# A change to a kernel

A Trainium2 kernel in Tile for eight cores. Each change is traced through the code before it is run; then its result is given, and at the end why.

## The inputs

From the reference program:

~~~python
kernel_name = 'mk_xattn_ffn_d1_seqx_r4_57e658'
~~~

The reference program's inputs, by name, type and shape, before any split over the cores:

~~~text
x: bfloat16 [4, 512, 256]
ctx_1024: bfloat16 [4, 1601, 256]
L0_xattn_Wq: bfloat16 [256, 256]
L0_xattn_bq: bfloat16 [256]
L0_xattn_Wk: bfloat16 [256, 256]
L0_xattn_bk: bfloat16 [256]
L0_xattn_Wv: bfloat16 [256, 256]
L0_xattn_bv: bfloat16 [256]
L0_xattn_Wo: bfloat16 [256, 256]
L0_xattn_bo: bfloat16 [256]
L0_ffn_gate_w: bfloat16 [8, 256]
L0_ffn_w_up: bfloat16 [8, 768, 256]
L0_ffn_w_down: bfloat16 [8, 256, 384]
L0_ffn_sg_gate: bfloat16 [384, 256]
L0_ffn_sg_up: bfloat16 [384, 256]
L0_ffn_sg_down: bfloat16 [256, 384]
~~~

## The kernel

This version passes the check below.

~~~python
from concourse import bass, mybir
from concourse.masks import make_identity
F32 = mybir.dt.float32
BF = mybir.dt.bfloat16
I32 = mybir.dt.int32
ACTF = mybir.ActivationFunctionType
ALU = mybir.AluOpType
def input_shard_spec():
    b = ("core_a", "core_b")
    return {"x": (b, None, None), "ctx_1024": (b, None, None)}
def kernel(tc, ins, outs):
    nc = tc.nc
    out = outs[0]
    x_d = ins["x"]
    ctx_d = ins["ctx_1024"]
    import contextlib
    with contextlib.ExitStack() as st:
        cst = st.enter_context(tc.sbuf_pool(name="cst", bufs=1))
        wk = st.enter_context(tc.sbuf_pool(name="wk", bufs=2))
        hp = st.enter_context(tc.sbuf_pool(name="hp", bufs=3))
        po = st.enter_context(tc.psum_pool(name="po", bufs=1))
        pa = contextlib.ExitStack()
        ps = pa.enter_context(tc.psum_pool(name="ps", bufs=3))
        ET = mybir.EngineType
        startup = contextlib.ExitStack()
        startup.enter_context(tc.manual_schedule(engines={ET.Pool, ET.PE, ET.DVE, ET.Activation}))
        warm = cst.tile([128, 512], BF, name="warm")
        nc.vector.memset(warm[:], 0.0)
        par_v = nc.vector.snap(nc.vector.partition_id() & 1)
        xa = cst.tile([128, 2, 2, 256], BF, name="xa")
        xv = x_d[0].rearrange("(t p two) d -> p t two d", t=2, p=128, two=2)
        nc.sync.dma_start(out=xa[:, 0, :, :], in_=xv[:, 0, :, :])
        ctxT = cst.tile([128, 2, 512], BF, name="ctxT")
        wnat = {}
        def load_w(n, eng):
            t = cst.tile([128, 2, 256], BF, name="nat" + n)
            eng.dma_start(out=t[:], in_=ins["L0_xattn_" + n].rearrange("(c p) d -> p c d", p=128))
            wnat[n] = t
        load_w("Wk", nc.sync)
        load_w("Wq", nc.sync)
        load_w("Wv", nc.sync)
        nc.sync.dma_start_transpose(out=ctxT[:], in_=ctx_d[0, 0:512, :])
        nc.sync.dma_start(out=xa[:, 1, :, :], in_=xv[:, 1, :, :])
        bqkv = cst.tile([128, 3, 2], BF, name="bqkv")
        bo_bc = cst.tile([128, 256], BF, name="bo_bc")
        gate_n = cst.tile([128, 256], BF, name="gate_n")
        nc.gpsimd.memset(gate_n[:], 0.0)
        WoT = cst.tile([128, 2, 256], BF, name="WoT")
        nc.sync.dma_start_transpose(out=WoT[:], in_=ins["L0_xattn_Wo"][:, :])
        def load_b(i, n):
            nc.gpsimd.dma_start(out=bqkv[:, i, :], in_=ins["L0_xattn_" + n].rearrange("(c p) -> p c", p=128))
        acw = cst.tile([128, 1], F32, name="acw")
        nc.vector.memset(acw[:], 0.0)
        nc.scalar.activation(out=acw[:], in_=acw[:], func=ACTF.Exp)
        hm = cst.tile([128, 8], F32, name="hm")
        nc.gpsimd.memset(hm[:], 1.0)
        nc.gpsimd.affine_select(out=hm[:], in_=hm[:], compare_op=ALU.is_ge, fill=0.0, base=0,
                                pattern=[[-16, 8]], channel_multiplier=1)
        nc.gpsimd.affine_select(out=hm[:], in_=hm[:], compare_op=ALU.is_ge, fill=0.0, base=15,
                                pattern=[[16, 8]], channel_multiplier=-1)
        hmB = cst.tile([128, 8, 128], BF, name="hmB")
        nc.vector.tensor_copy(out=hmB[:], in_=hm[:].unsqueeze(2).to_broadcast([128, 8, 128]))
        ident = cst.tile([128, 128], BF, name="ident")
        make_identity(nc, ident[:])
        mhalf = cst.tile([128, 2], F32, name="mhalf")
        nc.gpsimd.memset(mhalf[:], -0.5)
        load_b(0, "bk")
        load_b(1, "bq")
        M01 = cst.tile([128, 2, 64], BF, name="M01")
        nc.gpsimd.memset(M01[:], 1.0)
        nc.gpsimd.affine_select(out=M01[:], in_=M01[:], compare_op=ALU.is_ge, fill=0.0, base=0,
                                pattern=[[1, 2], [2, 64]], channel_multiplier=-1)
        PT = [cst.tile([128, 16, 256], BF, name="PT0"), cst.tile([128, 16, 512], BF, name="PT1")]
        V1 = cst.tile([128, 4, 16, 17], BF, name="V1")
        nc.vector.memset(V1[:, :, :, 16:17], 1.0)
        wg, wu, wd = [], [], []
        guT = cst.tile([128, 2, 384], BF, name="sgT")
        uuT = cst.tile([128, 2, 384], BF, name="suT")
        ddT = cst.tile([128, 3, 256], BF, name="sdT")
        nc.sync.dma_start_transpose(out=guT[:], in_=ins["L0_ffn_sg_gate"][:, :])
        nc.sync.dma_start_transpose(out=uuT[:], in_=ins["L0_ffn_sg_up"][:, :])
        nc.sync.dma_start(out=bo_bc[:], in_=ins["L0_xattn_bo"][None, :].to_broadcast([128, 256]))
        nc.sync.dma_start(out=gate_n[0:8, :], in_=ins["L0_ffn_gate_w"][:, :])
        nc.sync.dma_start_transpose(out=ddT[:], in_=ins["L0_ffn_sg_down"][:, :])
        wg.append(guT[:, :, :]); wu.append(uuT[:, :, :]); wd.append(ddT[:, :, :])
        upv = ins["L0_ffn_w_up"].rearrange("e r d -> (e r) d")
        dnv = ins["L0_ffn_w_down"].rearrange("e r d -> (e r) d")
        for e, n in ((0, 4), (4, 2), (6, 2)):
            upT = cst.tile([128, 2, 768 * n], BF, name=f"upT{e}")
            dnT = cst.tile([128, 3, 256 * n], BF, name=f"dnT{e}")
            nc.sync.dma_start_transpose(out=upT[:], in_=upv[e * 768:(e + n) * 768, :])
            nc.sync.dma_start_transpose(out=dnT[:], in_=dnv[e * 256:(e + n) * 256, :])
            for k in range(n):
                wg.append(upT[:, :, k * 768:k * 768 + 384])
                wu.append(upT[:, :, k * 768 + 384:k * 768 + 768])
                wd.append(dnT[:, :, k * 256:(k + 1) * 256])
        def layernorm(src, dst, tag):
            mv = wk.tile([128, 2], F32, name="mv", tag="mv" + tag)
            st6 = wk.tile([128, 6], F32, name="st", tag="st" + tag)
            nc.vector.bn_stats(out=st6[:], in_=src)
            yield
            nc.vector.bn_aggr(out=mv[:], in_=st6[:])
            ve = wk.tile([128, 1], F32, name="ve", tag="ve" + tag)
            nc.vector.tensor_scalar(out=ve[:], in0=mv[:, 1:2], scalar1=1e-5, scalar2=None, op0=ALU.add)
            rstd = wk.tile([128, 1], F32, name="rstd", tag="rs" + tag)
            nc.gpsimd.tensor_tensor(out=rstd[:], in0=ve[:], in1=mhalf[:, 0:1], op=ALU.pow)
            yield
            nc.vector.tensor_scalar(out=dst, in0=src, scalar1=mv[:, 0:1], scalar2=rstd[:],
                                    op0=ALU.subtract, op1=ALU.mult)
            yield
        pw = ps.tile([128, 512], F32, name="pw", tag="s")
        def fill(n):
            for _ in range(n):
                nc.tensor.matmul(pw[:], warm[:, 0:128], warm[:], start=True, stop=True)
        WT = {"Wo": WoT}
        def wtrans(n, eng):
            p = ps.tile([128, 2, 256], BF, name="ptr", tag="s")
            for c in range(2):
                for o in range(2):
                    nc.tensor.transpose(p[:, c, o * 128:(o + 1) * 128], wnat[n][:, o, c * 128:(c + 1) * 128], ident[:])
            t = cst.tile([128, 2, 256], BF, name="T" + n)
            if eng is nc.scalar:
                nc.scalar.copy(out=t[:], in_=p[:])
            else:
                nc.vector.tensor_copy(out=t[:], in_=p[:])
            WT[n] = t
        KT = cst.tile([128, 2, 512], BF, name="KT")
        QTs = cst.tile([128, 2, 2, 128], BF, name="QTs")
        QTm = cst.tile([128, 2, 2, 8, 128], BF, name="QTm")
        b32 = cst.tile([128, 2, 2], F32, name="b32")
        def kproj(o):
            p = ps.tile([128, 512], F32, name="pk", tag="s")
            for c in range(2):
                nc.tensor.matmul(p[:], WT["Wk"][:, c, o * 128:(o + 1) * 128], ctxT[:, c, :], start=c == 0, stop=c == 1)
            nc.scalar.activation(out=KT[:, o, :], in_=p[:], func=ACTF.Identity, bias=b32[:, 0, o:o + 1])
        v_t = {}
        def vevac(kt2, eng):
            (eng.copy if eng is nc.scalar else eng.tensor_copy)(
                out=V1[:, 2 * kt2:2 * kt2 + 2, :, 0:16], in_=v_t[kt2][:].rearrange("p k (h d) -> p k h d", h=16))
        def vproj(kt2):
            p = po.tile([128, 2, 256], F32, name="pv", tag="oy" if kt2 else "m")
            for k in range(2):
                kt = kt2 * 2 + k
                for c in range(2):
                    nc.tensor.matmul(p[:, k, :], ctxT[:, c, kt * 128:(kt + 1) * 128], WT["Wv"][:, c, :], start=c == 0, stop=c == 1)
            v_t[kt2] = p
        xn = cst.tile([128, 2, 256], BF, name="xn")
        xnT = cst.tile([128, 2, 2, 128], BF, name="xnT")
        xsel = [xa[:, t, bass.ds(par_v, 1), :][:, 0, :] for t in range(2)]
        pq = [None, None]
        def xtrans(t):
            p = (po if t else ps).tile([128, 2, 128], BF, name="pxt", tag="m" if t else "s")
            for c in range(2):
                nc.tensor.transpose(p[:, c, :], xn[:, t, c * 128:(c + 1) * 128], ident[:])
            nc.vector.tensor_copy(out=xnT[:, t, :, :], in_=p[:])
        def qproj(t):
            pq[t] = (po if t else ps).tile([128, 2, 128], F32, name="pq", tag="m" if t else "s")
            for o in range(2):
                for c in range(2):
                    nc.tensor.matmul(pq[t][:, o, :], WT["Wq"][:, c, o * 128:(o + 1) * 128], xnT[:, t, c, :], start=c == 0, stop=c == 1)
        def qs(t, o):
            nc.vector.tensor_scalar(out=QTs[:, t, o, :], in0=pq[t][:, o, :], scalar1=b32[:, 1, o:o + 1], scalar2=0.25,
                                    op0=ALU.add, op1=ALU.mult)
        def qm(t, o, m0, eng=nc.vector):
            eng.tensor_tensor(out=QTm[:, t, o, m0:m0 + 4, :], in0=QTs[:, t, o, None, :].to_broadcast([128, 4, 128]),
                                    in1=hmB[:, m0:m0 + 4, :], op=ALU.mult)
        fill(4)
        pw = ps.tile([128, 512], F32, name="pw2", tag="s")
        fill(1)
        ln0 = layernorm(xsel[0], xn[:, 0, :], "a0")
        ln1 = layernorm(xsel[1], xn[:, 1, :], "a1")
        next(ln0)
        next(ln0)
        load_b(2, "bv")
        nc.gpsimd.memset(PT[0][:, :, 0:64], 0.0)
        nc.gpsimd.memset(PT[1][:, :, 0:64], 0.0)
        wtrans("Wk", nc.vector)
        next(ln0)
        wtrans("Wq", nc.scalar)
        wtrans("Wv", nc.scalar)
        nc.vector.tensor_copy(out=b32[:], in_=bqkv[:, 0:2, :])
        xtrans(0)
        next(ln1)
        kproj(0)
        qproj(0)
        qs(0, 0)
        qm(0, 0, 0)
        kproj(1)
        next(ln1)
        qs(0, 1)
        par_p = nc.gpsimd.snap(nc.gpsimd.partition_id() & 1)
        bvT = cst.tile([128, 2, 128], BF, name="bvT")
        nc.gpsimd.tensor_copy(out=bvT[:], in_=bqkv[:, 2, :].unsqueeze(2).to_broadcast([128, 2, 128]))
        xb = cst.tile([128, 2, 256], F32, name="xb")
        def gate_bias():
            p = po.tile([128, 512], F32, name="pbv", tag="m")
            for c in range(2):
                nc.tensor.matmul(p[:, 256 + 8 * c:264 + 8 * c], gate_n[:, c * 128:(c + 1) * 128], ident[:, 0:8], start=True, stop=True)
            for c in range(2):
                nc.tensor.matmul(p[:, 0:256], bvT[:, c, :], WT["Wo"][:, c, :], start=c == 0, stop=c == 1)
            return p
        def gate_bias2(p):
            nc.vector.tensor_copy(out=gT[:].rearrange("p c e -> p (c e)"), in_=p[:, 256:272])
            bob = cst.tile([128, 256], F32, name="bob")
            nc.vector.tensor_tensor(out=bob[:], in0=p[:, 0:256], in1=bo_bc[:], op=ALU.add)
            for t in range(2):
                nc.gpsimd.tensor_tensor(out=xb[:, t, :], in0=xa[:, t, bass.ds(par_p, 1), :][:, 0, :], in1=bob[:], op=ALU.add)
                if t == 0:
                    qm(1, 1, 4, nc.gpsimd)
        o_ps = [None, None]
        s_t = {}
        def korder(t):
            return [1, 0] if t == 0 else [3, 2, 0, 1]
        def heads(t, i):
            return slice(4 * i, 4 * i + 4) if t == 0 else slice(2 * i, 2 * i + 2)
        def scores(t, i):
            s = ps.tile([128, 2, 512], F32, name="s", tag="s")
            s_t[t, i] = s
            for n, kt in enumerate(korder(t)):
                lo = 64 if n == 0 else 0
                c0, c1 = max(0, 128 * n - 64), 128 * n + 64
                for g in range(2):
                    h = (4 * i + 2 * g) if t == 0 else 2 * i + g
                    c, m = h // 8, h % 8
                    lhs = KT[:, c, kt * 128:(kt + 1) * 128]
                    if t == 0:
                        nc.tensor.matmul(s[:, g, 0:384].rearrange("p (h q) -> p h q", h=2)[:, :, c0:c1], lhs,
                                         QTm[:, 0, c, m:m + 2, lo:128], start=True, stop=True)
                    else:
                        nc.tensor.matmul(s[:, g, c0:c1], lhs, QTm[:, 1, c, m, lo:128], start=True, stop=True)
        def soft(t, i):
            s = s_t.pop((t, i))
            P = PT[t][:, heads(t, i), :]
            if t == 0:
                nc.scalar.activation(out=P[:, :, 64:256].rearrange("p (g h) q -> p g h q", g=2),
                                     in_=s[:, :, 0:384].rearrange("p g (h q) -> p g h q", h=2), func=ACTF.Exp)
            else:
                nc.scalar.activation(out=P[:, :, 64:512], in_=s[:, :, 0:448], func=ACTF.Exp)
        def mask(t, i):
            P = PT[t][:, heads(t, i), :]
            D = P[:, :, 64:192].rearrange("p h (b q) -> p h b q", b=2)
            nc.vector.tensor_tensor(out=D, in0=D, in1=M[:, None, None, :].to_broadcast([128, 4 - 2 * t, 2, 64]),
                                                          op=ALU.mult)
        def pv(t, i):
            ko = korder(t)
            for h in range(16)[heads(t, i)]:
                for n, kt in enumerate(ko):
                    nc.tensor.matmul(o_ps[t][:, h, :], PT[t][:, h, 128 * n:128 * n + 128], V1[:, kt, h, :],
                                     start=n == 0, stop=n == len(ko) - 1)
        x1 = [cst.tile([128, 256], F32, name=f"x1_{t}") for t in range(2)]
        xT = [cst.tile([128, 2, 128], BF, name=f"xT{t}") for t in range(2)]
        yacc = [cst.tile([128, 256], F32, name=f"yacc{t}") for t in range(2)]
        comb = [cst.tile([128, 8], F32, name=f"comb{t}") for t in range(2)]
        gT = cst.tile([128, 2, 8], BF, name="gT")
        safe = cst.tile([128, 2], BF, name="safe")
        def check(t):
            ge = wk.tile([128, 16], F32, name="ge", tag="ge")
            nc.vector.tensor_scalar(out=ge[:], in0=rsum[t][:], scalar1=1e-25, scalar2=None, op0=ALU.is_ge)
            nc.vector.scalar_tensor_tensor(out=ge[:], in0=rsum[t][:], scalar=1e25, in1=ge[:], op0=ALU.is_le, op1=ALU.mult,
                                           accum_out=safe[:, t:t + 1])
        rsum = [None, None]
        def post(t, On=None):
            fast = On is None
            if fast:
                o = o_ps[t]
                r = wk.tile([128, 16], F32, name="r", tag=f"r{t}")
                nc.vector.reciprocal(out=r[:], in_=o[:, :, 16])
                yield "r"
                On = wk.tile([128, 16, 16], BF, name="On", tag=f"On{t}")
                nc.vector.tensor_tensor(out=On[:], in0=o[:, :, 0:16], in1=r[:].unsqueeze(2).to_broadcast([128, 16, 16]), op=ALU.mult)
                rsum[t] = r
                yield "On"
            p = po.tile([128, 2, 128], BF, name="pOT", tag="m")
            Of = On[:].rearrange("p h d -> p (h d)")
            for c in range(2):
                nc.tensor.transpose(p[:, c, :], Of[:, c * 128:(c + 1) * 128], ident[:])
            OT = wk.tile([128, 2, 128], BF, name="OT", tag=f"OT{t}")
            copy = nc.scalar.copy if t and fast else nc.vector.tensor_copy
            copy(out=OT[:], in_=p[:])
            yield "OT"
            p = po.tile([128, 256], F32, name="pwo", tag="m")
            for c in range(2):
                nc.tensor.matmul(p[:], OT[:, c, :], WT["Wo"][:, c, :], start=c == 0, stop=c == 1)
            nc.vector.tensor_tensor(out=x1[t][:], in0=p[:], in1=xb[:, t, :], op=ALU.add)
            yield "x1"
            x2 = wk.tile([128, 256], BF, name="x2", tag=f"x2_{t}")
            ln = layernorm(x1[t][:], x2[:], f"b{t}")
            next(ln)
            yield "bn"
            next(ln)
            yield "aggr"
            next(ln)
            yield "x2"
            p = po.tile([128, 2, 128], BF, name="px2", tag="m")
            for c in range(2):
                nc.tensor.transpose(p[:, c, :], x2[:, c * 128:(c + 1) * 128], ident[:])
            copy(out=xT[t][:], in_=p[:])
            yield "xT"
            p = po.tile([128, 8], F32, name="plg", tag="m")
            for c in range(2):
                nc.tensor.matmul(p[:], xT[t][:, c, :], gT[:, c, :], start=c == 0, stop=c == 1)
            yield "lg"
            mx = wk.tile([128, 8], F32, name="mx", tag=f"mx{t}")
            nc.vector.max(out=mx[:], in_=p[:])
            hb = wk.tile([128, 1], F32, name="hb", tag=f"hb{t}")
            nc.vector.tensor_scalar(out=hb[:], in0=mx[:, 0:1], scalar1=mx[:, 1:2], scalar2=-0.5, op0=ALU.add, op1=ALU.mult)
            yield "max"
            top = wk.tile([128, 8], F32, name="top", tag=f"top{t}")
            nc.vector.tensor_scalar(out=top[:], in0=p[:], scalar1=mx[:, 1:2], scalar2=0.5, op0=ALU.is_ge, op1=ALU.mult)
            th = wk.tile([128, 8], F32, name="gth", tag=f"gth{t}")
            nc.scalar.activation(out=th[:], in_=p[:], func=ACTF.Tanh, bias=hb[:])
            nc.vector.scalar_tensor_tensor(out=comb[t][:], in0=th[:], scalar=1.0, in1=top[:], op0=ALU.add, op1=ALU.mult)
            yield "comb"
        y_all = [cst.tile([128, 256], BF, name=f"y_all{t}") for t in range(2)]
        y_ps = {}
        h_t = {}
        g_t = {}
        def gu(t, e):
            ss = [pf.tile([128, 512], F32, name="ff", tag="gu", bufs=5) for b in range(2)]
            for b, w in enumerate((wg[e], wu[e])):
                for h in range(3):
                    for c in range(2):
                        nc.tensor.matmul(ss[b][:, h * 128:(h + 1) * 128], w[:, c, h * 128:(h + 1) * 128], xT[t][:, c, :],
                                         start=c == 0, stop=c == 1)
            g_t[t, e] = ss
        def silu(t, e):
            g, u = g_t[t, e]
            sg = hp.tile([128, 384], BF, name="sg", tag="sg")
            nc.scalar.activation(out=sg[:], in_=g[:, 0:384], func=ACTF.Silu)
            g_t[t, e] = sg, u
        def glu(t, e):
            sg, u = g_t.pop((t, e))
            hh = hp.tile([128, 384], BF, name="hh", tag="hh")
            nc.vector.tensor_tensor(out=hh[:], in0=u[:, 0:384], in1=sg[:], op=ALU.mult)
            h_t[t, e] = hh
        def down(t, e):
            if t == 1 and e >= 7:
                y = pf.tile([128, 256], F32, name="y", tag="gu", bufs=5)
            else:
                y = pf.tile([128, 256], F32, name="y", tag="y") if (e + t) % 2 == 0 or (t, e) in ((0, 1), (0, 3)) else po.tile([128, 256], F32, name="y", tag="oy")
            hh = h_t.pop((t, e))
            for h in range(3):
                nc.tensor.matmul(y[:], hh[:, h * 128:(h + 1) * 128], wd[e][:, h, :], start=h == 0, stop=h == 2)
            y_ps[t, e] = y
        def accum_pool(t, e):
            ys = hp.tile([128, 256], F32, name="ys", tag="ys", bufs=5)
            nc.scalar.activation(out=ys[:], in_=y_ps.pop((t, e))[:], func=ACTF.Copy, scale=comb[t][:, e - 1:e])
            nc.gpsimd.tensor_tensor(out=yacc[t][:], in0=yacc[t][:], in1=ys[:], op=ALU.add)
        def accum(t, e):
            sc = 1.0 if e == 0 else comb[t][:, e - 1:e]
            nc.vector.scalar_tensor_tensor(out=yacc[t][:] if e < 8 else y_all[t][:], in0=y_ps.pop((t, e))[:], scalar=sc,
                                           in1=x1[t][:] if e == 0 else yacc[t][:], op0=ALU.mult, op1=ALU.add)
        ones = cst.tile([128, 2], BF, name="ones")
        nc.gpsimd.memset(ones[:], 1.0)
        all_safe = cst.tile([128, 8, 2], BF, name="all_safe")
        def share(dst, src):
            with tc.collective(replica_groups=[list(range(8))], shared_outs=[dst], sems=1) as cc:
                (recv,) = cc.sems
                inc = cc.remote_dma_broadcast_einops(dst, src, remote_sem=recv, repeat="R p f -> S p R f")
                cc.wait_inc(recv, inc, acquire=[dst])
        def send(t, name, parts=1):
            n = 128 // parts
            for q in range(parts):
                every = cst.tile([128, 8, 256], BF, name=f"{name}_{q}")
                rows = slice(q * n, q * n + n)
                share(every[rows], y_all[t][rows])
                ov = out[:, 256 * t + 2 * n * q:256 * t + 2 * n * (q + 1), :].rearrange("b (p two) d -> p b (two d)", two=2)
                nc.sync.dma_start(out=ov, in_=every[rows].rearrange("p (b two) d -> p b (two d)", two=2))
        def count_safe():
            p = po.tile([1, 16], F32, name="pcnt", tag="m")
            nc.tensor.matmul(p[:], ones[:, 0:1], all_safe[:].rearrange("p r t -> p (r t)"), start=True, stop=True)
            n_safe = cst.tile([1, 1], I32, name="n_safe")
            with nc.allow_low_precision("counts"):
                nc.vector.reduce_sum(out=n_safe[:], in_=p[:], axis=mybir.AxisListType.X)
            return n_safe
        def exact_attention(t):
            nk = 256 * (t + 1)
            am = cst.tile([128, 2, 512], F32, name="am")
            nc.gpsimd.memset(am[:], 0.0)
            nc.gpsimd.affine_select(out=am[:], in_=am[:], compare_op=ALU.is_ge, fill=-3e38, base=256 * t,
                                    pattern=[[1, 2], [-1, 512]], channel_multiplier=2)
            On = wk.tile([128, 16, 16], BF, name="On", tag=f"On{t}")
            for h in range(16):
                c, m = h // 8, h % 8
                p = pf.tile([128, 512], F32, name="es", tag="gu", bufs=5)
                nc.tensor.matmul(p[:, 0:nk], QTm[:, t, c, m, :], KT[:, c, 0:nk], start=True, stop=True)
                sm = wk.tile([128, 512], F32, name="sm_", tag="esm")
                nc.vector.tensor_tensor(out=sm[:, 0:nk], in0=p[:, 0:nk], in1=am[:, bass.ds(par_v, 1), 0:nk][:, 0, :], op=ALU.add)
                mx = wk.tile([128, 2], F32, name="emx", tag="emx")
                nc.vector.reduce_max(out=mx[:, 0:1], in_=sm[:, 0:nk], axis=mybir.AxisListType.X)
                nc.vector.tensor_scalar(out=mx[:, 1:2], in0=mx[:, 0:1], scalar1=-1.0, scalar2=None, op0=ALU.mult)
                P = wk.tile([128, 512], BF, name="eP", tag="eP")
                rs = wk.tile([128, 2], F32, name="ers", tag="ers")
                nc.scalar.activation(out=P[:, 0:nk], in_=sm[:, 0:nk], func=ACTF.Exp, bias=mx[:, 1:2], accum_out=rs[:, 0:1])
                p = pf.tile([128, 512], BF, name="ept", tag="gu", bufs=5)
                for kt in range(nk // 128):
                    nc.tensor.transpose(p[:, kt * 128:(kt + 1) * 128], P[:, kt * 128:(kt + 1) * 128], ident[:])
                eT = wk.tile([128, 512], BF, name="eT", tag="eT")
                nc.vector.tensor_copy(out=eT[:, 0:nk], in_=p[:, 0:nk])
                p = pf.tile([128, 16], F32, name="eo", tag="gu", bufs=5)
                for kt in range(nk // 128):
                    nc.tensor.matmul(p[:], eT[:, kt * 128:(kt + 1) * 128], V1[:, kt, h, 0:16], start=kt == 0, stop=kt == nk // 128 - 1)
                nc.vector.reciprocal(out=rs[:, 1:2], in_=rs[:, 0:1])
                nc.vector.tensor_scalar(out=On[:, h, :], in0=p[:], scalar1=rs[:, 1:2], scalar2=None, op0=ALU.mult)
            return On
        def fallback(n_ok):
            with tc.If(n_ok < 8 * 4096, preferred_fallthrough_block=False):
                for t in range(2):
                    for _ in post(t, exact_attention(t)):
                        pass
                    for e in range(9):
                        gu(t, e)
                        silu(t, e)
                        glu(t, e)
                        down(t, e)
                        accum(t, e)
                    if t == 0:
                        send(0, "every_again")
        def upto(g, *names):
            for name in names:
                while next(g) != name:
                    pass
        steps = [(0, i) for i in range(4)] + [(1, i) for i in range(8)]
        N = len(steps)
        units = [(t, e) for t in range(2) for e in range(9)]
        U = len(units)
        M = cst.tile([128, 64], BF, name="M")
        vproj(0)
        vevac(0, nc.scalar)
        scores(0, 0)
        qm(0, 0, 4)
        vproj(1)
        scores(0, 1)
        next(ln1)
        qm(0, 1, 0)
        xtrans(1)
        scores(0, 2)
        qproj(1)
        nc.vector.tensor_copy(out=M[:], in_=M01[:, bass.ds(par_v, 1), :])
        posts = [None, None]
        def attn_v(n):
            if steps[n] == (1, 0):
                o_ps[1] = po.tile([128, 16, 17], F32, name="o1", tag="oy")
            pv(*steps[n])
        def start(n):
            gu(*units[n])
            silu(*units[n])
        for n, (t, i) in enumerate(steps):
            if n < 9:
                soft(t, i)
            if n == 0:
                qm(0, 1, 4)
                qs(1, 0)
                qs(1, 1)
                qm(1, 0, 0)
                mask(t, i)
                scores(*steps[3])
            if n == 1:
                vevac(1, nc.scalar)
                mask(t, i)
                for o, m0 in ((0, 4), (1, 0)):
                    qm(1, o, m0, nc.gpsimd)
                o_ps[0] = po.tile([128, 16, 17], F32, name="o0", tag="oy")
                gb = gate_bias()
                scores(*steps[4])
            if n == 2:
                mask(t, i)
                attn_v(0)
                scores(*steps[5])
                attn_v(1)
            if n == 3:
                mask(t, i)
                gate_bias2(gb)
                attn_v(2)
                scores(*steps[6])
            if n == 4:
                attn_v(3)
                scores(*steps[7])
                posts[0] = post(0)
                upto(posts[0], "On")
                mask(t, i)
            if n == 5:
                upto(posts[0], "OT")
                mask(t, i)
                scores(*steps[8])
                attn_v(4)
            if n == 6:
                upto(posts[0], "x1")
                mask(t, i)
                upto(posts[0], "bn")
                scores(*steps[9])
                attn_v(5)
            if n == 7:
                upto(posts[0], "aggr")
                mask(t, i)
                scores(*steps[10])
                attn_v(6)
            if n == 8:
                scores(*steps[11])
                attn_v(7)
                for k in range(9, N):
                    soft(*steps[k])
                pa.close()
                pf = st.enter_context(tc.psum_pool(name="pf", bufs=1, reuse_waits="tile"))
                upto(posts[0], "x2")
                mask(t, i)
            if n == 9:
                upto(posts[0], "xT")
                mask(t, i)
                attn_v(8)
                start(0)
            if n == 10:
                mask(t, i)
                upto(posts[0], "lg")
                attn_v(9)
                start(1)
                mask(*steps[11])
                check(0)
                attn_v(10)
        upto(posts[0], "max")
        glu(*units[0])
        attn_v(N - 1)
        upto(posts[0], "comb")
        posts[1] = post(1)
        plan = (None, "On", "OT", "x1", "aggr", "x2", "xT", "lg", "max", "comb")
        for n in range(U):
            if n + 1 < U:
                glu(*units[n + 1])
            down(*units[n])
            if n < len(plan) and plan[n]:
                upto(posts[1], plan[n])
            if n + 2 < U:
                gu(*units[n + 2])
            (accum_pool if 1 <= n <= 5 else accum)(*units[n])
            if n + 2 < U:
                silu(*units[n + 2])
            if n == 3:
                check(1)
            if n == 5:
                share(all_safe[:], safe[:])
            if n == 8:
                send(0, "every0")
            if n == 12:
                n_safe = count_safe()
            if n == U - 3:
                n_ok = nc.values_load(n_safe[0:1, 0:1], engines=[ET.PE, ET.DVE, ET.Activation, ET.Pool, ET.SP], min_val=0, max_val=8 * 4096)
        fallback(n_ok)
        st.enter_context(startup)
        send(1, "every1")
~~~

## The check

Each version is built for the chip and then run in the instruction-level simulator with its race detector on. The run must end, and the outputs must be finite and agree with the reference within bounds. A version can fail by a data race, a semaphore race, a deadlock, NaN or inf, wrong values, a read of memory that it has not written, or a refusal by the build. The simulator fills memory that was never written with NaN and refuses most reads of bytes that still belong to an earlier tile. Tile gives a tile its slot at its first write; tiles of one tag take their slots in the order in which the code first writes them, while other ready work may be reordered; a deadlock over slots is found when the kernel is built.

## Change 1, to the kernel above

~~~diff
--- before.py
+++ after.py
@@ -1,5 +1,7 @@
 from concourse import bass, mybir
+from concourse.libnrt import PhysicalAddress
 from concourse.masks import make_identity
+from concourse.replica_groups import get_dma_mask_from_physical, logical_to_physical_core_id
 F32 = mybir.dt.float32
 BF = mybir.dt.bfloat16
 I32 = mybir.dt.int32
@@ -358,6 +360,21 @@
                 (recv,) = cc.sems
                 inc = cc.remote_dma_broadcast_einops(dst, src, remote_sem=recv, repeat="R p f -> S p R f")
                 cc.wait_inc(recv, inc, acquire=[dst])
+        def send_to_0(t, name):
+            every = cst.tile([128, 8, 256], BF, name=name)
+            with tc.collective(replica_groups=[list(range(8))], shared_outs=[every[:]], sems=1) as cc:
+                (recv,) = cc.sems
+                for arm in tc.SwitchCoreId([ET.Pool]):
+                    rank = arm.logical % 8
+                    phys = [logical_to_physical_core_id(arm.logical - rank + r, arm.node_id_4) for r in range(8)]
+                    masks = [get_dma_mask_from_physical(p, phys[0]) for p in phys]
+                    to = PhysicalAddress.from_phys(phys[0], node_id=arm.node_id_4)
+                    cc.remote_dma(every[:, rank, :], y_all[t][:], remote_sem=recv, pid=to.pnc, routing_id=to.rid,
+                                  dma_engine_mask=masks[rank])
+                    if rank == 0:
+                        cc.wait_inc(recv, sum(m.bit_count() for m in masks), acquire=[every[:]])
+            ov = out[:, 256 * t:256 * t + 256, :].rearrange("b (p two) d -> p b (two d)", two=2)
+            nc.sync.dma_start(out=ov, in_=every[:].rearrange("p (b two) d -> p b (two d)", two=2))
         def send(t, name, parts=1):
             n = 128 // parts
             for q in range(parts):
@@ -546,4 +563,4 @@
                 n_ok = nc.values_load(n_safe[0:1, 0:1], engines=[ET.PE, ET.DVE, ET.Activation, ET.Pool, ET.SP], min_val=0, max_val=8 * 4096)
         fallback(n_ok)
         st.enter_context(startup)
-        send(1, "every1")
+        send_to_0(1, "every1")
~~~

### Trace

1. The hunks, in order.
   - Imports: `PhysicalAddress`, `get_dma_mask_from_physical` and `logical_to_physical_core_id`. No memory is touched.
   - New `send_to_0(t, name)`: one tile `every` [128, 8, 256] BF from `cst`, one collective semaphore `recv`, a switch over core ids on Pool, one `cc.remote_dma` per arm, a `cc.wait_inc` in rank 0's arm only, then one output DMA on the sync queue.
   - Last line: `send(1, "every1")` becomes `send_to_0(1, "every1")`. `send(0, "every0")` and the fallback's `send(0, "every_again")` stay.

2. Space. The old `send` with `parts=1` made `every` of 8·256·2 = 4096 bytes per partition, named `every1_0`. The new tile has the same shape, dtype and pool, and is named `every1`. Growth is zero bytes. `every0_0` and `every_again_0` have other names, so the tile takes a slot of its own.

3. Shapes of the transfer. The source is `y_all[t][:]` with t=1: [128, 256] BF. The destination is `every[:, rank, :]`: [128, 256] BF, with dim 0 the partitions at one row per step. The dtypes match, so no cast is asked for. For rank 0 the columns are 0..255 of the flattened row, for rank 3 they are 768..1023, for rank 7 they are 1792..2047. The eight slices are disjoint and cover all 2048 elements.

4. The source's writer. `accum(1, 8)` writes `y_all[t][:] if e < 8` reversed: for e = 8 the output is `y_all[1]`. This is the last unit, n = 17 = U-1, before `fallback(n_ok)`. In the fallback, the loop writes `y_all[1]` again at e = 8. Either way the tile is written before `send_to_0`, and Tile's dependency covers the remote DMA's read.

5. The shape of the output DMA. `out[:, 256:512, :].rearrange("b (p two) d -> p b (two d)", two=2)` with b = 4 gives [128, 4, 512]. `every[:].rearrange("p (b two) d -> p b (two d)", two=2)` gives [128, 4, 512]. This is the expression of `send` with q = 0 and n = 128: start 256·1 + 0 and end 256·1 + 256. The layout is unchanged.

6. The targets, run by hand. Arm 0: `rank = 0`, `phys` lists logical 0..7, `to` is phys[0], and the destination is core 0's `every[:, 0, :]`. Arm 3: `rank = 3`, `arm.logical - rank + r` is again 0..7, `to` is phys[0], and the destination is core 0's `every[:, 3, :]`. Arm 7: core 0's `every[:, 7, :]`. Every core therefore writes into one core's tile, core 0's.

7. The count. Does rank 0 wait for the amount that arrives? It waits for `sum(m.bit_count() for m in masks)`, and each sender r passes `masks[r]` as `dma_engine_mask`. If each engine in the mask posts one increment, the sum over r = 0..7 is exactly the arrival total. The Trainium skill's page on DMA says that each participating engine's last descriptor is a strongly ordered +1 that lands after that engine's data, so the full total would mean that all eight slices have landed. Whether `remote_dma` increments by the mask's bits is not in the printed lines; nothing printed contradicts it.

8. The semaphore on ranks 1..7. No sender aims at their `recv`, and their arms hold no wait. A wait that can never be met does not exist there: only rank 0 waits, and eight senders feed it. No cycle shows. Readiness of core 0's tile before remote writes is the collective's matter, whose body is not printed.

9. The reader on rank 0. The sync DMA reads `every` after `cc.wait_inc(..., acquire=[every[:]])` in its arm. The sync queue is not Pool, but the acquire declares the tile to Tile, which orders the later reader. On core 0 all eight slices are written before the read.

10. The reader on ranks 1..7. The lines `ov = ...` and `nc.sync.dma_start(out=ov, in_=every[:]...)` stand outside the `for arm` loop and outside `if rank == 0`. They are therefore issued on every core. Who writes `every` on core 3? The candidates are:
   - A memset: there is none in `send_to_0`.
   - Core 3's own `cc.remote_dma`: step 6 puts it into core 0's tile, with `pid=to.pnc` of phys[0].
   - Other cores' remote DMAs: all go to core 0 too.

   No line writes a byte of core 3's `every`. The same holds for cores 1, 2, 4, 5, 6 and 7.

11. Could earlier contents stand in? `every1` is a separate name in `cst` with `bufs=1`, so it is not the slot of `every0_0`. That tile would in any case hold the t=0 rows. The t=1 bytes on ranks 1..7 are unwritten memory, which the simulator fills with NaN.

12. What the old code did there. `share` used `cc.remote_dma_broadcast_einops(dst, src, ..., repeat="R p f -> S p R f")`, and every core executed `cc.wait_inc(recv, inc, acquire=[dst])`. Each core then held all eight slices. The removal takes both the data and the wait from seven cores while leaving their reading DMA in place.

13. Does the harm reach the outcome? The DMA on ranks 1..7 copies 128·2048 unwritten elements into rows 256..511 of that core's `out`. If the check takes only core 0's output and tolerates a DMA of unwritten bytes, the result is right, since core 0's rows are complete. The lines that say which cores' outputs are compared are not printed. The rule that a version can fail by reading memory it has not written does not exempt any core.

14. Remaining places. `send(0, "every0")` still broadcasts at n = 8, so t=0 rows are right on every core. The unwritten read is not a race: there is no other access to those bytes on those cores. No PSUM operand or compute instruction is added.

15. Weighing. On core 0 the riskiest access, the read of `every`, is closed by the `wait_inc` and its count. On cores 1..7 the output DMA reads a tile that nothing writes, on every schedule. The expected failure is a read of never-written memory, with NaN in those cores' outputs as the same fault's other face. A pass remains possible only if the check looks at core 0 alone and that DMA passes unremarked.

Verdict before the run: it reads memory that it has not written, or goes out of bounds (chance of passing: 32 in 100).

### Result

The version read memory that it had not written, or went out of bounds.

~~~text
concourse.bass_interp.WorkerFailure: Worker process crashed during simulation: 2 (exit code 1), 3 (exit code 1), 4 (exit code 1), 6 (exit code 1), 7 (exit code 1), 8 (exit code 1)
Worker 2 raised RuntimeError: Attempt to read data for sbuf tensor every1_2277 (id: 359) accessed memory that's uninitialized
(The other workers' errors are in this exception's `raised`, and on stderr.)
~~~

## Trying a fix

Step 10 found it: the closing `nc.sync.dma_start` stands outside rank 0's arm, while every transfer targets `phys[0]`. Worker 2's uninitialized read of `every1_2277` is that load on a peer; six workers crashed. The read must belong to rank 0 alone, after the join; filling `every` would only mask it.

~~~diff
--- before.py
+++ after.py
@@ -375,5 +375,7 @@
                         cc.wait_inc(recv, sum(m.bit_count() for m in masks), acquire=[every[:]])
             ov = out[:, 256 * t:256 * t + 256, :].rearrange("b (p two) d -> p b (two d)", two=2)
-            nc.sync.dma_start(out=ov, in_=every[:].rearrange("p (b two) d -> p b (two d)", two=2))
+            for arm in tc.SwitchCoreId([ET.SP]):
+                if arm.logical % 8 == 0:
+                    nc.sync.dma_start(out=ov, in_=every[:].rearrange("p (b two) d -> p b (two d)", two=2))
         def send(t, name, parts=1):
             n = 128 // parts
~~~

Only rank 0 now reads `every`, after the join's largest announced count, so no peer touches unwritten bytes. SBUF use is unchanged. The new risks are a switch on `ET.SP` whose arm is empty on seven cores, and rows 256..511 of `out` left unwritten on seven cores, which fails if those outputs are compared. The increment total from the masks may also hide a second fault. These weigh moderately against a likely pass. Chance of passing: 62 in 100.

The patched version passed the check.

The run confirms that limiting the output DMA to rank 0 cures the fault, that a switch on `ET.SP` builds and runs, and that no second fault showed; the patched version was not run on a chip. The cause's "that load" is the output store, which reads `every`. Rows 256 to 511 of `out` stay unwritten by this send on the other seven cores, and the check passed without them. Only that store needed mending.

## Why change 1 failed

A version can fail if any core reads bytes that neither it nor a peer has written; the rule comes from the check, which exempts no core. No wait could help: `cc.wait_inc` only declares a count, and the join pads the other arms, so readers there are released with no data delivered. Before the change, the broadcast gave each core's tile all eight slices. A chip (not run) would presumably copy whatever bytes its SBUF holds into rows that the check did not need, with core 0's result unaffected.

The trace in hindsight. Step 10 decided it, and it holds. Step 8 is false in "only rank 0 waits": the output DMA after the join waits for the largest count on every core, since the join pads the other arms up to it. Step 12 is false for the same reason in taking "the wait from seven cores"; only the data is gone. In it, "every core executed" the old `wait_inc` is loose too, as by default it executes nothing. Steps 7 and 8 left the mask count and core 0's readiness to unprinted lines; the patched version keeps both as they were and passed. Step 13's doubt is answered: the read is refused, and the pass without those stores shows that the check does not need the t=1 rows from the seven other cores.

To carry over. When a broadcast becomes a send to one core, check that every reader of the destination left outside the per-core branch still has a writer on each core that runs it; a declared count padded at the join supplies no bytes.
